# A change to a kernel

A Trainium2 kernel in raw Bass. Each change is traced through the code before it is run; then its result is given, and at the end why.

## The inputs

From the reference program:

~~~python
kernel_name = 'mk_flamingo_gated_d1_seqx_r4_394ff0'
~~~

The reference program's inputs, by name, type and shape:

~~~text
x: float32 [16, 128, 1024]
ctx_4096: float32 [16, 128, 1024]
g_xattn: float32 [1]
g_ffn: float32 [1]
L0_xattn_weight: float32 [128, 128, 3]
L0_ffn_W_res: float32 [16, 1024]
L0_ffn_W_pre: float32 [4, 1024]
L0_ffn_W_post: float32 [4, 1024]
L0_ffn_H_res_base: float32 [4, 4]
L0_ffn_H_pre_base: float32 [4]
L0_ffn_H_post_base: float32 [4]
L0_ffn_gate: float32 [1]
L0_ffn_W_branch: float32 [256, 256]
~~~

## The kernel

This version passes the check below. Parts that the changes do not touch are left out, as marked.

~~~python
from contextlib import ExitStack
import concourse.bass as bass
from concourse import mybir
F32 = mybir.dt.float32
BF16 = mybir.dt.bfloat16
ALU = mybir.AluOpType
ACT = mybir.ActivationFunctionType
AX = mybir.AxisListType
P = 128
TAPS = 3
DOTS = 2
PARTS = 3
LN_EPS = 1e-5
RMS_EPS = 1.1920929e-07
COS_EPS = 1e-8
SINKHORN_ITERS = 50
SINKHORN_TAU = 0.1
def at(b, k=1, plus=0):
    reg, off = b
    return reg * (2 * k) + (off * k + plus)
def exists(b, n):
    return not isinstance(b[0], int) or 0 <= b[1] < n
def reused(b, depth):
    return not isinstance(b[0], int) or b[1] >= depth
# ... lines 25 to 28 left out
def later(b, d):
    return (b[0], b[1] + d)
def group_of(tap, c):
    return (TAPS * c + tap) // P
def build(nc, x, ctx4, g_xattn, g_ffn, weight, w_res, w_pre, w_post, res_base, pre_base, post_base, gate,
          w_branch, out):
    NB, C, T = x.shape
    NS = pre_base.shape[0]
    DC = T // NS
    NL = NS * NS + 2 * NS
    LP = 32
    NCH = T // P
    H = T // 2
    HS = NS // 2
    MIXT = (NS + 1) * HS - 1
    MIXD = NS * HS + 1
# ... lines 45 to 51 stand in the diff
            return stack.enter_context(nc.sbuf_tensor(name, shape, dt))
        def ps(name, shape, dt=F32):
            return stack.enter_context(nc.psum_tensor(name, shape, dt))
        def sem(name):
            return stack.enter_context(nc.semaphore(name))
        ident = sb("ident", [P, P])
# ... lines 58 to 69 left out
        crow = sb("crow", [P, LP])
        wsum = sb("wsum", [P, LP])
        gt = sb("gt", [P, 8])
        xs = [sb(f"xs{s}", [P, T]) for s in range(2)]
        es = [sb(f"es{s}", [P, T]) for s in range(2)]
        sq = [sb(f"sq{s}", [P, T + 2]) for s in range(2)]
        pr = [sb(f"pr{s}", [P, T + 2]) for s in range(2)]
# ... lines 77 to 87 left out
        eps = sb("eps", [P, 1])
# ... lines 89 to 91 left out
        sdx = sb("sdx", [P, 1])
# ... lines 93 to 96 left out
        bn2 = sb("bn2", [P, NB, 2, 6])
        xt = sb("xt", [P, NCH, P])
        lgs = sb("lgs", [P, P])
        keep = sb("keep", [P, NB + 2, T])
        mv = sb("mv", [P, NB, 2])
        raw = sb("raw", [P, NB, LP])
        ve = sb("ve", [P, NB])
        rstd = sb("rstd", [P, NB])
        rms = sb("rms", [P, NB])
        rs = sb("rs", [P, NB])
        mx = sb("mx", [P, NB, 2])
        logit = sb("logit", [P, NB, NL])
        tmp = sb("tmp", [P, NB, NL])
        z = sb("z", [P, NB, NS, NS])
        zm = sb("zm", [P, NB, NS])
        kk = sb("kk", [P, NB, NS, NS])
        kt = sb("kt", [P, NB, NS, NS])
        ssum = sb("ssum", [P, NB, NS])
        av = sb("av", [P, NB, NS])
        bv = sb("bv", [P, NB, NS])
        ln_ = sb("ln_", [P, NB, NS])
        aij = sb("aij", [P, NB, NS * NS])
        hpp = sb("hpp", [P, NB, 2, NS])
        hsum = sb("hsum", [P, NB, 2])
        bias = sb("bias", [P, NB])
        pbias = sb("pbias", [P, NB])
        coefs = sb("coefs", [P, NB, 32])
        dg = [sb(f"dg{s}", [P, MIXT, P]) for s in range(2)]
        dpre = [sb(f"dpre{s}", [P, NS, P]) for s in range(2)]
        xp = sb("xp", [P, DC])
        xpt = sb("xpt", [P, 2, P])
        ya = sb("ya", [P, NB, DC])
        DM = ps("DM", [P, 2, 512])
        ATT = [ps(f"ATT{k}", [P, 512]) for k in range(TAPS)]
        CV = [ps(f"CV{h}", [P, 512]) for h in range(2)]
        XT = ps("XT", [P, 512])
        DT = DM[:, 0]
        RP = DM[0:NCH * 9, 1, 3 * P:3 * P + P // 2].bitcast(BF16)
# ... lines 135 to 143 stand in the diff
        xin = [sem(f"s_xin{s}") for s in range(2)]
        kept = [sem(f"s_kept{s}") for s in range(2)]
        prod = [sem(f"s_prod{e}") for e in range(2)]
        sink = [sem(f"s_sink{e}") for e in range(2)]
        outd = [sem(f"s_outd{s}") for s in range(2)]
# ... lines 149 to 162 stand in the diff
            return keep[:, bass.ds(at(b, 1, 2), 1), j * DC:(j + 1) * DC].rearrange("p a t -> p (a t)")
        def y_of(b):
            return ya[:, bass.ds(at(b), 1), :].rearrange("p a c -> p (a c)")
        def out_of(b, i, n=1):
            return keep[:, bass.ds(at(b), 1), i * DC:(i + n) * DC].rearrange("p a t -> p (a t)")
        @block.sync
        def _(sp):
            def load_e(b):
# ... lines 171 to 177 stand in the diff
                sp.dma_start(xs[b[1] % 2][:], x[bass.ds(at(b), 1)].rearrange("a c t -> (a c) t")
                             ).then_inc(xin[b[1] % 2], 16)
            def keep_x2(b):
                n = ahead(sp, at(b))
                sp.wait_ge(S["x2"], at(b, 2, 2))
                sp.dma_start(keep[:, bass.ds(n + 2, 1), :].rearrange("p a t -> p (a t)"), x2[b[1] % 2][:]
                             ).then_inc(kept[b[1] % 2], 16)
            def step(u):
                if exists(later(u, 3), NB):
                    load_e(later(u, 3))
                keep_x2(u)
                if exists(later(u, 2), NB):
                    load_x(later(u, 2))
# ... lines 191 to 228 left out
        def _(pool):
# ... lines 230 to 240 left out
            for s in range(2):
                pool.memset(sq[s][:, 0:1], 0.0).then_inc(S["padz"], 1)
                pool.memset(sq[s][:, T + 1:T + 2], 0.0).then_inc(S["padz"], 1)
                pool.memset(pr[s][:, 0:1], 0.0).then_inc(S["padz"], 1)
                pool.memset(pr[s][:, T:T + 2], 0.0).then_inc(S["padz"], 1)
            pool.memset(gs[0][:, 0:1], 0.0).then_inc(S["padz"], 1)
            pool.memset(gs[2][:, T - 1:T], 0.0).then_inc(S["padz"], 1)
# ... lines 248 to 254 left out
            pool.memset(fold[:], 0.0).then_inc(S["fld"], 1)
            for g in range(4):
# ... lines 257 to 268 stand in the diff
                pool.wait_ge(S["sims"], at(b, 2, 2))
                if reused(b, 1):
                    pool.wait_ge(S["RP"], at(b))
                pool.tensor_tensor(split[:, :, :, 0], sims[:], one3, ALU.mult).then_inc(S["hi"], 1)
                pool.wait_ge(S["hi"], at(b, 1, 1))
                pool.tensor_tensor(rest[:], sims[:], split[:, :, :, 0], ALU.subtract).then_inc(S["res"], 1)
                pool.wait_ge(S["res"], at(b, 1, 1))
                pool.tensor_tensor(split[:, :, :, 1], rest[:], one3, ALU.mult).then_inc(S["mid"], 1)
# ... lines 277 to 318 stand in the diff
            act.wait_ge(S["ident"], 3)
            act.activation(ident_b[:], ident[:], ACT.Copy).then_inc(S["con"], 1)
            act.wait_ge(S["crs"], 1)
            act.activation(gt[:, 0:2], crow[:, 24:26], ACT.Tanh).then_inc(S["tan"], 1)
            act.activation(gt[:, 4:5], crow[:, 26:27], ACT.Exp, scale=-1.0).then_inc(S["tan"], 1)
            def square(b):
                s = b[1] % 2
                act.wait_ge(ein[s], at((b[0], b[1] // 2 * 2), 8, 16))
                if reused(b, 2):
                    act.wait_ge(S["dots"], at(b, 1, -1))
                act.activation(sq[s][:, 1:T + 1], es[s][:], ACT.Square).then_inc(S["sq"], 1)
            def dots_out(b):
                act.wait_ge(S["dots"], at(b, 1, 1))
# ... lines 332 to 352 left out
            def xt_out(b, h):
                act.wait_ge(S["XT"], at(b, 2, 1 + h))
                if h == 0 and reused(b, 1):
                    act.wait_ge(S["LGP"], at(b))
                act.activation(xt[:, 4 * h:4 * h + 4, :], XT[:].rearrange("p (a c) -> p a c", a=4), ACT.Copy
                               ).then_inc(S["xt"], 1)
            def lgp_out(b):
                act.wait_ge(S["LGP"], at(b, 1, 1))
                act.activation(lgs[:], LGP, ACT.Copy).then_inc(S["lgs"], 1)
            def rr_out(b):
                act.wait_ge(S["RP"], at(b, 1, 1))
                if reused(b, 2):
                    act.wait_ge(S["att"], at(b, 6, -6))
                act.activation(rr[b[1] % 2][:], RP, ACT.Copy).then_inc(S["rr"], 1)
            def lg_out(b):
# ... lines 368 to 406 stand in the diff
                for j in range(NS):
                    act.activation(dpre[b[1] % 2][:, j, :], ident[:], ACT.Copy, scale=coef(b, 20 + j)
                                   ).then_inc(S["dpre"], 1)
            def pre_out(b):
# ... lines 411 to 417 stand in the diff
                act.activation(xpt[:], XT[:, 0:2 * P].rearrange("p (a c) -> p a c", a=2), ACT.Copy
                               ).then_inc(S["xpt"], 1)
            def y_out(b):
                act.wait_ge(S["y"], at(b, 1, 1))
                act.activation(y_of(b), DT[:, 0:DC], ACT.Copy).then_inc(S["ysb"], 1)
            def ystep(b):
                pre_out(b)
                branch_out(b)
                if exists(later(b, 2), NB):
                    pre_diagonals(later(b, 2))
                y_out(b)
            act.wait_ge(S["cpre"], 1)
            pre_diagonals((0, 0))
# ... lines 431 to 449 stand in the diff
                    act.wait_ge(S["mixt"], at(b, HS, -HS))
                for i in range(HS):
                    act.activation(out_of(b, i), x2_of(b, 0), ACT.Identity, bias=coef(b, 24 + i),
                                   scale=coef(b, (NS + 1) * i)).then_inc(S["som"], 1)
            def mix_out(b, n):
# ... lines 455 to 476 stand in the diff
            pe.wait_ge(S["cdma"], 6 * 16)
            pe.matmul(XT[:, 0:27], ones[0:1, :], row[0:1, 0:27], start=True, stop=True).then_inc(S["cro"], 1)
            pe.wait_ge(S["wnat"], 16)
            wv = w_nat[:].rearrange("o (c k) -> o k c", k=TAPS)
            for k in range(TAPS):
                pe.transpose(CV[0][:, k * P:(k + 1) * P], wv[:, k, :], ident[:]).then_inc(S["wgt"], 1)
            def logit_weights():
                pe.wait_ge(S["wl1"], 64)
                pe.wait_ge(S["crs"], 1)
                for j in range(NCH):
                    pe.transpose(XT[:, 64 + j * LP:64 + (j + 1) * LP], wl_nat[:, j * P:(j + 1) * P],
                                 ident[0:LP, 0:LP]).then_inc(S["wlt"], 1)
            def logit_weight_sums():
                pe.wait_ge(S["wlc"], 1)
                for j in range(NCH):
                    i = pe.matmul(XT[:, 0:LP], ones[:], wl[:, j, :], start=(j == 0), stop=(j == NCH - 1))
                i.then_inc(S["wlt"], 1)
# ... lines 494 to 500 stand in the diff
                    for q in range(4):
                        i = pe.matmul(DT[32 * q:32 * q + 32, 0:QW + 2], unit[:, m, :],
                                      src[s][:, q * QW:(q + 1) * QW + 2], start=(m == 0),
                                      stop=(m == DOTS - 1), tile_position=(0, 32 * q))
                i.then_inc(S["dots"], 1)
# ... lines 506 to 537 left out
            def x2_turn(b, h):
# ... lines 539 to 549 left out
                i.then_inc(S["XT"], 1)
            def logits(b):
                pe.wait_ge(S["xt"], at(b, 2, 2))
                for r in range(2):
                    for g in range(4):
                        j = 4 * r + g
                        i = pe.matmul(LGP[32 * g:32 * g + 32, :], wl[:, j, :], xt[:, j, :], start=(r == 0),
                                      stop=(r == 1), tile_position=(0, 32 * g))
                i.then_inc(S["LGP"], 1)
            def logits_turn(b):
                pe.wait_ge(S["lgs"], at(b, 1, 1))
# ... lines 561 to 567 stand in the diff
                        spread(t, 0, k)
                if exists(l, NB):
                    x2_turn(l, 0)
                if exists(n, NB):
                    dots(n)
                if exists(l, NB):
                    x2_turn(l, 1)
                if exists(t, NB):
                    spread(t, 1, 0)
                    conv(t, 0, 0)
                if exists(n, NB):
                    dots_turn(n)
                if exists(t, NB):
                    for k in range(1, TAPS):
                        spread(t, 1, k)
                        conv(t, 0, k)
                if exists(l, NB):
                    logits(l)
                if first(t):
                    logit_weights()
                if exists(t, NB):
                    conv(t, 1, 0)
                    conv(t, 1, 1)
                if exists(n, NB):
                    sims_turn(n)
                if exists(t, NB):
                    conv(t, 1, 2)
                if first(t):
                    logit_weight_sums()
                if exists(l, NB):
                    logits_turn(l)
# ... lines 599 to 604 left out
            def pre(b):
                s = b[1] % 2
                pe.wait_ge(S["dpre"], at(b, NS, NS))
# ... lines 608 to 614 stand in the diff
                pe.wait_ge(S["pre"], at(b, 1, 1))
                if reused(b, 1):
                    pe.wait_ge(S["xpt"], at(b))
                for r in range(2):
                    i = pe.transpose(XT[:, r * P:(r + 1) * P], xp[:, r * P:(r + 1) * P], ident[:])
                i.then_inc(S["xpT"], 1)
            def branch(b):
                pe.wait_ge(S["xpt"], at(b, 1, 1))
                if reused(b, 1):
                    pe.wait_ge(S["ysb"], at(b))
                for r in range(2):
                    i = pe.matmul(DT[:, 0:DC], xpt[:, r, :], wb[:, r, :], start=(r == 0), stop=(r == 1))
                i.then_inc(S["y"], 1)
            def ystep(b):
                pre_turn(b)
                if exists(later(b, 1), NB):
                    pre(later(b, 1))
                branch(b)
            for s in range(2):
                pe.wait_ge(kept[s], 16 * NB // 2)
# ... lines 635 to 649 stand in the diff
                for j in range(last + 1):
# ... lines 651 to 667 stand in the diff
            for k in range(TAPS):
                edges = [min(c for c in range(C) if group_of(k, c) == g) for g in range(3)] + [C]
# ... lines 670 to 675 left out
            dve.tensor_copy(crow[:, 0:27], XT[:, 0:27]).then_inc(S["crs"], 1)
            dve.wait_ge(S["tan"], 2)
            dve.wait_ge(S["wgt"], 3)
            dve.tensor_scalar(wg[:].rearrange("p k o -> p (k o)"), CV[0][:, 0:TAPS * P], gt[:, 0:1], None,
                              ALU.mult).then_inc(S["wgv"], 1)
# ... lines 681 to 694 left out
            def scale_x(b, h, k):
                s = b[1] % 2
                lo, hi = h * H, (h + 1) * H
# ... lines 698 to 738 left out
            def residual(b, h):
                s = b[1] % 2
                dve.wait_ge(S["conv"], at(b, 6, 3 * h + 3))
                if h == 0 and reused(b, 2):
                    dve.wait_ge(kept[s], at((b[0], b[1] // 2 * 2), 8))
                    dve.wait_ge(S["XT"], at(b, 2, -2))
                dve.tensor_tensor(x2[s][:, h * H:(h + 1) * H], CV[h][:], xs[s][:, h * H:(h + 1) * H], ALU.add
                                  ).then_inc(S["x2"], 1)
            def stats_x2(b, h):
                s = b[1] % 2
# ... lines 749 to 767 stand in the diff
                    cosines(n)
                if exists(t, NB):
                    scale_x(t, 1, 2)
                if first(t):
# ... lines 772 to 877 stand in the diff
                elif j == 1:
                    dve.wait_ge(S["som"], at(b, HS, i + 1))
                else:
                    dve.wait_ge(S["mixd"], at(b, MIXD, HS * (j - 2) + i + 1))
                o = out_of(b, i)
# ... lines 883 to 903 stand in the diff
_OUTS = [((16, 128, 1024), 'float32')]
def kernel(**inputs):
# ... lines 906 to 915 left out
    for i, (shape, dtype) in enumerate(_OUTS):
# ... lines 917 to 922 left out
~~~

## The check

Each version is built for the chip and then run in the instruction-level simulator with its race detector on. The run must end, and the outputs must be finite and agree with the reference within bounds. A version can fail by a data race, a semaphore race, a deadlock, NaN or inf, wrong values, a read of memory that it has not written, or a refusal by the build. The simulator fills memory that was never written with NaN and refuses most reads of bytes that still belong to an earlier tile.

## Change 1, to the kernel above

~~~diff
--- before.py
+++ after.py
@@ -45,7 +45,11 @@
     HB = NB // 2
     halves = (slice(0, HB), slice(HB, NB))
     HALFWAY = SINKHORN_ITERS // 2
+    PA = HALFWAY // (HB - 2)
+    PM = HALFWAY // HB
+    FIRST = HB + 2
     QW = T // 4
+    assert PA * (HB - 2) == HALFWAY - 1 == PM * HB
     assert NS == 4 and C == P and H == 512 and NB % 2 == 0 and DC == 2 * P
     with ExitStack() as stack:
         def sb(name, shape, dt=F32):
@@ -135,9 +139,10 @@
         LGP = XT[:, 0:P]
         LG = XT[:, 0:LP]
         MB = [CV, ATT[0:2]]
+        PB = [ATT[2], DM[:, 1]]
         names = """wlz cdma ident unit pick sel wnat wl1 wlt wlc wgt cro crs tan tanv wgv fld padz con
             sq pr dots dsb dT nm nq inv ww sims hi res mid split RP rr att g sumx mvx ssq sdx rsx ws conv x2
-            bn2 mv XT xt LGP lgs LG raw v1 a1 v2 ch
+            bn2 mv XT xt LGP lgs LG raw ch ve rstd rms rs z kk hpp lnab cmix
             cpre dpre xpm pre xpT xpt y ysb seen mixd som dg mixt mixo"""
         S = {n: sem("s_" + n) for n in names.split()}
         ein = [sem(f"s_ein{s}") for s in range(2)]
@@ -149,14 +154,45 @@
         block = stack.enter_context(nc.Block())
         def last(t):
             return isinstance(t[0], int) and t[1] == NB
-        def steps(eng, step):
+        def nothing(t, k):
+            pass
+        def steps(eng, step, setup=nothing, iteration=nothing):
             for t in range(-2, 2):
                 step((0, t))
-            with eng.Fori(1, NB // 2 - 1) as i:
+            with eng.Fori(1, HB // 2) as i:
                 step((i, 0))
                 step((i, 1))
-            for t in range(NB - 2, NB + 1):
-                step((0, t))
+            step((0, HB))
+            step((0, HB + 1), setup)
+            with eng.Fori(FIRST // 2, NB // 2 - 1) as i:
+                step((i, 0), iteration)
+                step((i, 1), iteration)
+            step((0, NB - 2), iteration)
+            step((0, NB - 1), iteration)
+            step((0, NB))
+        def msteps(eng, mstep):
+            for t in range(0, 2):
+                mstep((0, t), True)
+            with eng.Fori(1, HB // 2 - 1) as i:
+                mstep((i, 0), True)
+                mstep((i, 1), True)
+            for t in range(HB - 2, HB):
+                mstep((0, t), True)
+            with eng.Fori(HB // 2, NB // 2 - 1) as i:
+                mstep((i, 0), False)
+                mstep((i, 1), False)
+            for t in range(NB - 2, NB):
+                mstep((0, t), False)
+        def half_a(t, k):
+            final = isinstance(t[0], int) and t[1] == NB - 1
+            if k >= 2 * (PA + final):
+                return None
+            return at(t, PA, k // 2 - PA * FIRST), k % 2
+        def half_m(t, k):
+            start = isinstance(t[0], int) and t[1] == 0
+            if k >= 2 * (PM + start):
+                return None
+            return at(t, PM, HALFWAY + 1 - start + k // 2), k % 2
         def coef(b, c, n=1):
             return coefs[:, bass.ds(at(b), 1), c:c + n].rearrange("p a l -> p (a l)")
         def x2_of(b, j):
@@ -171,7 +207,7 @@
                 n = ahead(sp, at(b))
                 if reused(b, 2):
                     sp.wait_ge(S["sq"], at(b, 1, -1))
-                    sp.wait_ge(S["pr"], at(b, 1, -1))
+                    sp.wait_ge(S["pr"], at(b, 4, -4))
                 sp.dma_start(es[b[1] % 2][:], ctx4[bass.ds(n, 1)].rearrange("a c t -> (a c) t")
                              ).then_inc(ein[b[1] % 2], 16)
             def load_x(b):
@@ -257,12 +293,14 @@
                 pool.wait_ge(S["fld"], g + 1)
                 pool.affine_select(out=fold[:], in_=fold[:], compare_op=ALU.not_equal, fill=1.0, base=-32 * g,
                                    pattern=[[-1, LP]], channel_multiplier=1).then_inc(S["fld"], 1)
-            def products(b):
-                s = b[1] % 2
-                pool.wait_ge(ein[s], at((b[0], b[1] // 2 * 2), 8, 16))
-                if reused(b, 2):
-                    pool.wait_ge(S["dots"], at(b, 1, -1))
-                pool.tensor_tensor(pr[s][:, 1:T], es[s][:, 1:T], es[s][:, 0:T - 1], ALU.mult
+            def products(b, q):
+                s = b[1] % 2
+                if q == 0:
+                    pool.wait_ge(ein[s], at((b[0], b[1] // 2 * 2), 8, 16))
+                    if reused(b, 2):
+                        pool.wait_ge(S["dots"], at(b, 1, -1))
+                lo, hi = max(q * QW, 1), (q + 1) * QW
+                pool.tensor_tensor(pr[s][:, lo:hi], es[s][:, lo:hi], es[s][:, lo - 1:hi - 1], ALU.mult
                                    ).then_inc(S["pr"], 1)
             one3 = ones[:, 0:3 * NCH].rearrange("p (q m) -> p q m", m=3)
             def split3(b):
@@ -277,42 +315,68 @@
                 pool.wait_ge(S["mid"], at(b, 1, 1))
                 pool.tensor_tensor(split[:, :, :, 2], rest[:], split[:, :, :, 1], ALU.subtract
                                    ).then_inc(S["split"], 1)
-            def step(t):
-                if exists(later(t, 2), NB):
-                    products(later(t, 2))
+            def multiply(i, n, e):
+                hs = halves[e]
+                v = (bv, av)[n][:, hs]
+                pool.wait_ge(sink[e], i * 4 + (2 * n + 1))
+                pool.tensor_tensor(kt[:, hs], kk[:, hs], v.unsqueeze(2 + n).broadcast_to([P, HB, NS, NS]),
+                                   ALU.mult).then_inc(prod[e], 1)
+            def multiply_a(t, k):
+                h = half_a(t, k)
+                if h:
+                    multiply(*h, 0)
+            def step(t, beside=nothing):
+                for q in range(4):
+                    beside(t, q)
+                    if exists(later(t, 2), NB):
+                        products(later(t, 2), q)
+                beside(t, 4)
+                beside(t, 5)
                 if exists(later(t, 1), NB):
                     split3(later(t, 1))
-            steps(pool, step)
-            pool.wait_ge(S["a1"], 5)
-            def multiply(i):
-                for n in range(2):
-                    for e, hs in enumerate(halves):
-                        v = (bv, av)[n][:, hs]
-                        v = v.unsqueeze(2 + n).broadcast_to([P, HB, NS, NS])
-                        if n or not isinstance(i, int) or i:
-                            pool.wait_ge(sink[e], i * 4 + 2 * n)
-                        pool.tensor_tensor(kt[:, hs], kk[:, hs], v, ALU.mult).then_inc(prod[e], 1)
-            def run(start, end, unroll):
-                with pool.Fori(start, end, unroll) as i:
-                    for u in range(unroll):
-                        multiply(i + u)
-            multiply(0)
-            run(1, HALFWAY, 4)
-            pool.wait_ge(S["a1"], 8)
-            multiply(HALFWAY)
-            run(HALFWAY + 1, SINKHORN_ITERS, 4)
-            pool.wait_ge(S["v1"], 6)
-            def diagonals(b):
-                if reused(b, 2):
+                for k in range(6, 10):
+                    beside(t, k)
+            steps(pool, step, nothing, multiply_a)
+            pool.wait_ge(S["kk"], 3)
+            with pool.Fori(0, HALFWAY, 5) as i:
+                for u in range(5):
+                    for n in range(2):
+                        multiply(i + (HALFWAY + u), n, 0)
+                        multiply(i + u, n, 1)
+            pool.wait_ge(S["cmix"], 1)
+            def diagonals(b, c):
+                if c == 0 and reused(b, 2):
                     pool.wait_ge(S["mixt"], at(b, HS, -HS))
-                pool.tensor_tensor(dg[b[1] % 2][:], ident[:].unsqueeze(1).broadcast_to([P, MIXT, P]),
-                                   coef(b, HS * (NS + 1), MIXT).unsqueeze(2).broadcast_to([P, MIXT, P]), ALU.mult
-                                   ).then_inc(S["dg"], 1)
-            diagonals((0, 0))
-            diagonals((0, 1))
-            with pool.Fori(1, NB // 2) as i:
-                diagonals((i, 0))
-                diagonals((i, 1))
+                pool.tensor_tensor(dg[b[1] % 2][:, 3 * c:3 * c + 3], ident[:].unsqueeze(1).broadcast_to([P, 3, P]),
+                                   coef(b, HS * (NS + 1) + 3 * c, 3).unsqueeze(2).broadcast_to([P, 3, P]),
+                                   ALU.mult).then_inc(S["dg"], 1)
+            def mstep(t):
+                n = later(t, 1)
+                for k in range(3):
+                    multiply(*half_m(t, k), 1)
+                for c in range(3):
+                    multiply(*half_m(t, 3 + c), 1)
+                    if exists(n, HB):
+                        diagonals(n, c)
+                for k in (6, 7):
+                    if half_m(t, k):
+                        multiply(*half_m(t, k), 1)
+            for c in range(3):
+                diagonals((0, 0), c)
+            pool.wait_ge(S["kk"], 4)
+            for t in range(0, 2):
+                mstep((0, t))
+            with pool.Fori(1, HB // 2 - 1) as i:
+                mstep((i, 0))
+                mstep((i, 1))
+            for t in range(HB - 2, HB):
+                mstep((0, t))
+            pool.wait_ge(S["cmix"], 2)
+            with pool.Fori(HB // 2, NB // 2) as i:
+                for c in range(3):
+                    diagonals((i, 0), c)
+                for c in range(3):
+                    diagonals((i, 1), c)
         @block.scalar
         def _(act):
             act.wait_ge(S["unit"], 2 + DOTS)
@@ -368,39 +432,61 @@
                 act.wait_ge(S["LG"], at(b, 1, 1))
                 act.activation(raw[:, bass.ds(at(b), 1), :].rearrange("p a l -> p (a l)"), LG, ACT.Copy
                                ).then_inc(S["raw"], 1)
-            def step(t):
+            def setup(t, k):
+                sinkhorn_start(0, k)
+            def sinkhorn_start(e, k):
+                hs = halves[e]
+                if k == 0:
+                    act.wait_ge(S["ve"], e + 1)
+                    act.activation(rstd[:, hs], ve[:, hs], ACT.Sqrt).then_inc(S["rstd"], 1)
+                if k == 1:
+                    act.wait_ge(S["rms"], e + 1)
+                    act.activation(rs[:, hs], rms[:, hs], ACT.Sqrt).then_inc(S["rs"], 1)
+                if k == 2:
+                    act.wait_ge(S["z"], e + 1)
+                    act.activation(kk[:, hs], z[:, hs], ACT.Exp).then_inc(S["kk"], 1)
+                    act.activation(bv[:, hs], zm[:, hs], ACT.Exp).then_inc(sink[e], 1)
+                if k == 2 and e == 0:
+                    act.activation(gt[:, 7:8], eps[:], ACT.Sqrt)
+            def step(t, beside=nothing):
                 f, n, l = later(t, 2), later(t, 1), later(t, -1)
                 if exists(l, NB):
                     xt_out(l, 0)
                 if exists(f, NB):
                     square(f)
                 if first(n):
-                    act.activation(sdx[:], eps[:], ACT.Sqrt)
+                    act.activation(gt[:, 7:8], eps[:], ACT.Sqrt)
+                beside(t, 0)
                 if exists(n, NB):
                     dots_out(n)
                 if exists(l, NB):
                     xt_out(l, 1)
+                beside(t, 1)
                 if exists(n, NB):
                     sqrt_sims(n)
                     mean_x(n)
                     deviation_x(n)
                 if last(t):
-                    act.wait_ge(S["v1"], 1)
-                    act.activation(rstd[:], ve[:], ACT.Sqrt).then_inc(S["a1"], 1)
+                    sinkhorn_start(1, 0)
                 if exists(l, NB):
                     lgp_out(l)
                 if exists(n, NB):
                     rr_out(n)
                 if last(t):
-                    act.wait_ge(S["v1"], 2)
-                    act.activation(rs[:], rms[:], ACT.Sqrt).then_inc(S["a1"], 1)
+                    sinkhorn_start(1, 1)
                 if exists(l, NB):
                     lg_out(l)
-            steps(act, step)
-            act.wait_ge(S["v1"], 3)
-            act.activation(hpp[:], hpp[:], ACT.Exp).then_inc(S["a1"], 1)
-            act.activation(kk[:], z[:], ACT.Exp).then_inc(S["a1"], 1)
-            act.activation(bv[:], zm[:], ACT.Exp).then_inc(S["a1"], 1)
+                beside(t, 2)
+            steps(act, step, setup)
+            def logarithms(e, its):
+                act.wait_ge(sink[e], 1 + 4 * its)
+                act.activation(ln_[:, halves[e]], bv[:, halves[e]], ACT.Ln).then_inc(S["lnab"], 1)
+                act.activation(av[:, halves[e]], av[:, halves[e]], ACT.Ln).then_inc(S["lnab"], 1)
+            logarithms(0, HALFWAY)
+            act.wait_ge(S["z"], 2)
+            act.activation(kk[:, halves[0]], z[:, halves[0]], ACT.Exp).then_inc(S["kk"], 1)
+            sinkhorn_start(1, 2)
+            act.activation(hpp[:], hpp[:], ACT.Exp).then_inc(S["hpp"], 1)
             def pre_diagonals(b):
                 if reused(b, 2):
                     act.wait_ge(S["xpm"], at(b, 1, -1))
@@ -411,7 +497,7 @@
                 act.wait_ge(S["xpm"], at(b, 1, 1))
                 if reused(b, 1):
                     act.wait_ge(S["xpT"], at(b))
-                act.activation(xp[:], CV[b[1] % 2][:, 0:DC], ACT.Identity, bias=coef(b, 28)
+                act.activation(xp[:], PB[b[1] % 2][:, 0:DC], ACT.Identity, bias=coef(b, 28)
                                ).then_inc(S["pre"], 1)
             def branch_out(b):
                 act.wait_ge(S["xpT"], at(b, 1, 1))
@@ -431,19 +517,9 @@
             pre_diagonals((0, 1))
             ystep((0, 0))
             ystep((0, 1))
-            with act.Fori(1, NB // 4) as i:
+            with act.Fori(1, HB // 2) as i:
                 ystep((i, 0))
                 ystep((i, 1))
-            act.wait_ge(S["v1"], 4)
-            act.activation(av[:], av[:], ACT.Ln).then_inc(S["a1"], 1)
-            act.activation(ln_[:], bv[:], ACT.Ln).then_inc(S["a1"], 1)
-            act.wait_ge(S["v1"], 5)
-            act.activation(kk[:], z[:], ACT.Exp).then_inc(S["a1"], 1)
-            with act.Fori(NB // 4, NB // 2 - 1) as i:
-                ystep((i, 0))
-                ystep((i, 1))
-            ystep((0, NB - 2))
-            ystep((0, NB - 1))
             def start_streams(b):
                 if reused(b, 2):
                     act.wait_ge(S["mixd"], at(b, MIXD, -MIXD))
@@ -455,22 +531,29 @@
                 act.wait_ge(S["mixt"], at(b, HS, HS - n))
                 act.activation(out_of(b, HS + n), MB[n][b[1] % 2][:, 0:DC], ACT.Identity,
                                bias=coef(b, 24 + HS + n)).then_inc(S["mixo"], 1)
-            def mstep(t):
+            def mstep(t, early):
+                if early:
+                    pre_out(later(t, HB))
                 mix_out(t, 1)
+                if early and t[1] == HB - 1:
+                    act.wait_ge(S["cmix"], 2)
                 if exists(later(t, 1), NB):
                     start_streams(later(t, 1))
+                if early:
+                    branch_out(later(t, HB))
                 mix_out(t, 0)
+                if early:
+                    if exists(later(t, HB + 2), NB):
+                        pre_diagonals(later(t, HB + 2))
+                    y_out(later(t, HB))
+            logarithms(1, HALFWAY)
             act.wait_ge(kept[0], 16 * NB // 2)
             act.wait_ge(kept[1], 16 * NB // 2)
-            act.wait_ge(S["v1"], 6)
+            act.wait_ge(S["cmix"], 1)
             start_streams((0, 0))
-            for t in range(0, 2):
-                mstep((0, t))
-            with act.Fori(1, NB // 2 - 1) as i:
-                mstep((i, 0))
-                mstep((i, 1))
-            for t in range(NB - 2, NB):
-                mstep((0, t))
+            act.wait_ge(S["z"], 3)
+            act.activation(kk[:, halves[1]], z[:, halves[1]], ACT.Exp).then_inc(S["kk"], 1)
+            msteps(act, mstep)
         @block.tensor
         def _(pe):
             pe.wait_ge(S["ident"], 3)
@@ -494,7 +577,7 @@
             def dots(b):
                 s = b[1] % 2
                 pe.wait_ge(S["sq"], at(b, 1, 1))
-                pe.wait_ge(S["pr"], at(b, 1, 1))
+                pe.wait_ge(S["pr"], at(b, 4, 4))
                 if reused(b, 1):
                     pe.wait_ge(S["sims"], at(b, 2))
                 for m, src in enumerate((sq, pr)):
@@ -561,7 +644,7 @@
                 if reused(b, 1):
                     pe.wait_ge(S["raw"], at(b))
                 pe.matmul(LG, lgs[:], fold[:], start=True, stop=True).then_inc(S["LG"], 1)
-            def step(t):
+            def step(t, beside=nothing):
                 n, l = later(t, 1), later(t, -1)
                 if exists(t, NB):
                     for k in range(TAPS):
@@ -608,7 +691,7 @@
                 if reused(b, 2):
                     pe.wait_ge(S["pre"], at(b, 1, -1))
                 for j in range(NS):
-                    i = pe.matmul(CV[s][:, 0:DC], dpre[s][:, j, :], x2_of(b, j), start=(j == 0),
+                    i = pe.matmul(PB[s][:, 0:DC], dpre[s][:, j, :], x2_of(b, j), start=(j == 0),
                                   stop=(j == NS - 1))
                 i.then_inc(S["xpm"], 1)
             def pre_turn(b):
@@ -635,15 +718,13 @@
             pre((0, 0))
             ystep((0, 0))
             ystep((0, 1))
-            with pe.Fori(1, NB // 2 - 1) as i:
+            with pe.Fori(1, HB // 2) as i:
                 ystep((i, 0))
                 ystep((i, 1))
-            ystep((0, NB - 2))
-            ystep((0, NB - 1))
             def mix(b, n):
                 s = b[1] % 2
                 if n == 1:
-                    pe.wait_ge(S["dg"], at(b, 1, 1))
+                    pe.wait_ge(S["dg"], at(b, 3, 3))
                 if reused(b, 2):
                     pe.wait_ge(S["mixo"], at(b, HS, -HS - n))
                 last = NS - n
@@ -651,17 +732,17 @@
                     i = pe.matmul(MB[n][s][:, 0:DC], dg[s][:, n * (NS + 1) + j, :],
                                   x2_of(b, j) if j < NS else y_of(b), start=(j == 0), stop=(j == last))
                 i.then_inc(S["mixt"], 1)
-            def mstep(t):
+            def mstep(t, early):
                 mix(t, 1)
+                if early:
+                    pre_turn(later(t, HB))
                 mix(t, 0)
-            pe.wait_ge(S["ysb"], NB)
-            for t in range(0, 2):
-                mstep((0, t))
-            with pe.Fori(1, NB // 2 - 1) as i:
-                mstep((i, 0))
-                mstep((i, 1))
-            for t in range(NB - 2, NB):
-                mstep((0, t))
+                if early:
+                    if exists(later(t, HB + 1), NB):
+                        pre(later(t, HB + 1))
+                    branch(later(t, HB))
+            pe.wait_ge(S["ysb"], HB)
+            msteps(pe, mstep)
         @block.vector
         def _(dve):
             dve.wait_ge(S["pick"], 3)
@@ -749,19 +830,22 @@
                 dve.wait_ge(S["x2"], at(b, 2, 1 + h))
                 dve.bn_stats(bn2[:, bass.ds(at(b), 1), h, :].rearrange("p a l -> p (a l)"),
                              x2[s][:, h * H:(h + 1) * H]).then_inc(S["bn2"], 1)
-            def step(t):
+            def step(t, beside=nothing):
                 n, l = later(t, 1), later(t, -1)
-                if exists(t, NB):
-                    for k in range(TAPS):
+                for k in range(TAPS):
+                    if exists(t, NB):
                         scale_x(t, 0, k)
+                    beside(t, k)
                 if exists(l, NB):
                     stats_x2(l, 1)
                 if exists(t, NB):
                     scale_x(t, 1, 0)
+                beside(t, 3)
                 if exists(n, NB):
                     norms(n)
                 if exists(t, NB):
                     scale_x(t, 1, 1)
+                beside(t, 4)
                 if exists(n, NB):
                     norms2(n)
                     norms3(n)
@@ -772,106 +856,141 @@
                     logit_weights()
                 if exists(t, NB):
                     residual(t, 0)
+                beside(t, 5)
                 if exists(n, NB):
                     scale_w(n)
                 if exists(t, NB):
                     stats_x2(t, 0)
+                beside(t, 6)
+                if exists(t, NB):
                     residual(t, 1)
+                for k in range(7, 10):
+                    beside(t, k)
                 if first(t):
                     logit_weight_sums()
-            steps(dve, step)
             ch = [0]
             def link(ins):
                 ch[0] += 1
                 ins.then_inc(S["ch"], 1)
                 dve.wait_ge(S["ch"], ch[0])
-            def wide(a, n):
-                return a.unsqueeze(2).broadcast_to([P, NB, n])
-            dve.wait_ge(S["bn2"], 2 * NB)
-            for b in range(NB):
-                dve.bn_aggr(mv[:, b, :], bn2[:, b]).then_inc(S["mv"], 1)
-            dve.wait_ge(S["mv"], NB)
+            def wide(a, hs, n):
+                return a[:, hs].unsqueeze(2).broadcast_to([P, hs.stop - hs.start, n])
+            def over_j(a, hs):
+                return a[:, hs].unsqueeze(3).broadcast_to([P, hs.stop - hs.start, NS, NS])
+            def over_i(a, hs):
+                return a[:, hs].unsqueeze(2).broadcast_to([P, hs.stop - hs.start, NS, NS])
             mean, var = mv[:, :, 0], mv[:, :, 1]
-            dve.tensor_scalar(ve[:], var, LN_EPS, None, ALU.add).then_inc(S["v1"], 1)
-            dve.wait_ge(S["a1"], 1)
-            link(dve.reciprocal(rstd[:], rstd[:]))
-            link(dve.tensor_tensor(rms[:], rstd[:], rstd[:], ALU.mult))
-            link(dve.tensor_tensor(rms[:], rms[:], var, ALU.mult))
-            link(dve.tensor_scalar(rms[:], rms[:], RMS_EPS, None, ALU.add))
-            dve.sem_inc(S["v1"], 1)
-            link(dve.tensor_tensor(tmp[:], wsum[:, 0:NL].unsqueeze(1).broadcast_to([P, NB, NL]),
-                                   wide(mean, NL), ALU.mult))
-            dve.wait_ge(S["raw"], NB)
-            link(dve.tensor_tensor(tmp[:], raw[:, :, 0:NL], tmp[:], ALU.subtract))
-            dve.wait_ge(S["a1"], 2)
-            link(dve.reciprocal(rs[:], rs[:]))
-            link(dve.tensor_tensor(rs[:], rs[:], rstd[:], ALU.mult))
-            link(dve.tensor_tensor(tmp[:], tmp[:], wide(rs[:], NL), ALU.mult))
-            link(dve.tensor_tensor(logit[:], tmp[:], crow[:, 0:NL].unsqueeze(1).broadcast_to([P, NB, NL]),
-                                   ALU.add))
-            pp = logit[:, :, 16:24].rearrange("p b (w n) -> p b w n", w=2)
-            link(dve.tensor_reduce(mx[:], pp, AX.X, ALU.max))
-            link(dve.tensor_tensor(hpp[:], pp, mx[:].unsqueeze(3).broadcast_to([P, NB, 2, NS]), ALU.subtract))
-            link(dve.tensor_scalar(z[:].rearrange("p b i j -> p b (i j)"), logit[:, :, 0:16], 1.0 / SINKHORN_TAU,
-                                   None, ALU.mult))
-            link(dve.tensor_reduce(zm[:], z[:], AX.X, ALU.max))
-            link(dve.tensor_tensor(z[:], z[:], zm[:].unsqueeze(3).broadcast_to([P, NB, NS, NS]), ALU.subtract))
-            link(dve.tensor_reduce(zm[:], z[:].rearrange("p b i j -> p b j i"), AX.X, ALU.max))
-            link(dve.tensor_tensor(z[:], z[:], zm[:].unsqueeze(2).broadcast_to([P, NB, NS, NS]), ALU.subtract))
-            dve.sem_inc(S["v1"], 1)
-            dve.wait_ge(S["a1"], 5)
-            link(dve.tensor_reduce(hsum[:], hpp[:], AX.X, ALU.add))
-            link(dve.reciprocal(hsum[:], hsum[:]))
-            link(dve.tensor_tensor(hpp[:], hpp[:], hsum[:].unsqueeze(3).broadcast_to([P, NB, 2, NS]), ALU.mult))
             c5 = coefs[:, :, 0:20].rearrange("p b (i j) -> p b i j", i=NS)
-            link(dve.tensor_tensor(coefs[:, :, 20:24], hpp[:, :, 0, :], wide(rstd[:], NS), ALU.mult))
-            link(dve.tensor_reduce(pbias[:], coefs[:, :, 20:24], AX.X, ALU.add))
-            link(dve.tensor_tensor(pbias[:], pbias[:], mean, ALU.mult))
-            link(dve.tensor_scalar(coefs[:, :, 28], pbias[:], -1.0, None, ALU.mult))
-            dve.sem_inc(S["cpre"], 1)
+            def variances(e):
+                hs = halves[e]
+                dve.wait_ge(S["bn2"], 2 * hs.stop)
+                for b in range(hs.start, hs.stop):
+                    dve.bn_aggr(mv[:, b, :], bn2[:, b]).then_inc(S["mv"], 1)
+                dve.wait_ge(S["mv"], hs.stop)
+                dve.tensor_scalar(ve[:, hs], var[:, hs], LN_EPS, None, ALU.add).then_inc(S["ve"], 1)
+            def squares(e):
+                hs = halves[e]
+                dve.wait_ge(S["rstd"], e + 1)
+                link(dve.reciprocal(rstd[:, hs], rstd[:, hs]))
+                link(dve.tensor_tensor(rms[:, hs], rstd[:, hs], rstd[:, hs], ALU.mult))
+                link(dve.tensor_tensor(rms[:, hs], rms[:, hs], var[:, hs], ALU.mult))
+                dve.tensor_scalar(rms[:, hs], rms[:, hs], RMS_EPS, None, ALU.add).then_inc(S["rms"], 1)
+            def logits(e):
+                hs = halves[e]
+                shape = [P, HB, NL]
+                link(dve.tensor_tensor(tmp[:, hs], wsum[:, 0:NL].unsqueeze(1).broadcast_to(shape),
+                                       wide(mean, hs, NL), ALU.mult))
+                dve.wait_ge(S["raw"], hs.stop)
+                link(dve.tensor_tensor(tmp[:, hs], raw[:, hs, 0:NL], tmp[:, hs], ALU.subtract))
+                dve.wait_ge(S["rs"], e + 1)
+                link(dve.reciprocal(rs[:, hs], rs[:, hs]))
+                link(dve.tensor_tensor(rs[:, hs], rs[:, hs], rstd[:, hs], ALU.mult))
+                link(dve.tensor_tensor(tmp[:, hs], tmp[:, hs], wide(rs, hs, NL), ALU.mult))
+                link(dve.tensor_tensor(logit[:, hs], tmp[:, hs], crow[:, 0:NL].unsqueeze(1).broadcast_to(shape),
+                                       ALU.add))
+            def exponents(e):
+                hs = halves[e]
+                zh, zmh = z[:, hs], zm[:, hs]
+                link(dve.tensor_scalar(zh.rearrange("p b i j -> p b (i j)"), logit[:, hs, 0:16],
+                                       1.0 / SINKHORN_TAU, None, ALU.mult))
+                link(dve.tensor_reduce(zmh, zh, AX.X, ALU.max))
+                link(dve.tensor_tensor(zh, zh, over_j(zm, hs), ALU.subtract))
+                link(dve.tensor_reduce(zmh, zh.rearrange("p b i j -> p b j i"), AX.X, ALU.max))
+                dve.tensor_tensor(zh, zh, over_i(zm, hs), ALU.subtract).then_inc(S["z"], 1)
+            def setup(t, k):
+                if k == 0:
+                    variances(0)
+                if k == 3:
+                    squares(0)
+                if k == 5:
+                    logits(0)
+                if k == 6:
+                    exponents(0)
             def total(i, n, e):
                 dve.wait_ge(prod[e], i * 2 + (n + 1))
                 w = kt[:, halves[e]]
                 dve.tensor_reduce(ssum[:, halves[e]], w.rearrange("p b i j -> p b j i") if n else w, AX.X,
                                   ALU.add).then_inc(sink[e], 1)
             def invert(i, n, e):
-                dve.wait_ge(sink[e], i * 4 + (2 * n + 1))
+                dve.wait_ge(sink[e], i * 4 + (2 * n + 2))
                 dve.reciprocal((av, bv)[n][:, halves[e]], ssum[:, halves[e]]).then_inc(sink[e], 1)
-            def iterate(i):
-                for n in range(2):
-                    for e in range(2):
-                        total(i, n, e)
-                        invert(i, n, e)
-            def run(start, end):
-                iterate(start)
-                with dve.Fori(start + 1, end, 4) as i:
-                    for u in range(4):
-                        iterate(i + u)
-                for e in range(2):
-                    dve.wait_ge(sink[e], 4 * end)
-            run(0, HALFWAY)
-            dve.sem_inc(S["v1"], 1)
+            def iterate_a(t, k):
+                h = half_a(t, k)
+                if h:
+                    total(*h, 0)
+                    invert(*h, 0)
+            def absorb(e):
+                hs = halves[e]
+                dve.wait_ge(S["lnab"], 2 * e + 2)
+                link(dve.tensor_tensor(z[:, hs], z[:, hs], over_j(av, hs), ALU.add))
+                dve.memset(bv[:, hs], 1.0).then_inc(S["ch"], 1)
+                ch[0] += 1
+                dve.tensor_tensor(z[:, hs], z[:, hs], over_i(ln_, hs), ALU.add).then_inc(S["z"], 1)
+            def mix_coefficients(e):
+                hs = halves[e]
+                ah = aij[:, hs]
+                a4 = ah.rearrange("p b (i j) -> p b i j", i=NS)
+                dve.wait_ge(sink[e], 1 + 4 * SINKHORN_ITERS)
+                link(dve.tensor_tensor(kt[:, hs], kk[:, hs], over_j(av, hs), ALU.mult))
+                link(dve.tensor_tensor(a4, kt[:, hs], over_i(bv, hs), ALU.mult))
+                link(dve.tensor_scalar(ah, ah, gt[:, 2:3], None, ALU.mult))
+                link(dve.tensor_scalar(aij[:, hs, 0:16:5], aij[:, hs, 0:16:5], gt[:, 3:4], None, ALU.add))
+                link(dve.tensor_tensor(ah, ah, wide(rs, hs, 16), ALU.mult))
+                link(dve.tensor_reduce(zm[:, hs], a4, AX.X, ALU.add))
+                link(dve.tensor_tensor(zm[:, hs], zm[:, hs], wide(mean, hs, NS), ALU.mult))
+                link(dve.tensor_scalar(coefs[:, hs, 24:28], zm[:, hs], -1.0, None, ALU.mult))
+                link(dve.tensor_copy(c5[:, hs, :, 0:NS], a4))
+                dve.tensor_scalar(coefs[:, hs, 0:20:6], aij[:, hs, 0:16:5], 1.0, None, ALU.add
+                                  ).then_inc(S["cmix"], 1)
+            steps(dve, step, setup, iterate_a)
+            every = slice(0, NB)
+            variances(1)
+            squares(1)
+            logits(1)
+            pp = logit[:, :, 16:24].rearrange("p b (w n) -> p b w n", w=2)
+            link(dve.tensor_reduce(mx[:], pp, AX.X, ALU.max))
+            link(dve.tensor_tensor(hpp[:], pp, mx[:].unsqueeze(3).broadcast_to([P, NB, 2, NS]), ALU.subtract))
+            absorb(0)
+            exponents(1)
+            dve.wait_ge(S["hpp"], 1)
+            link(dve.tensor_reduce(hsum[:], hpp[:], AX.X, ALU.add))
+            link(dve.reciprocal(hsum[:], hsum[:]))
+            link(dve.tensor_tensor(hpp[:], hpp[:], hsum[:].unsqueeze(3).broadcast_to([P, NB, 2, NS]), ALU.mult))
+            link(dve.tensor_tensor(coefs[:, :, 20:24], hpp[:, :, 0, :], wide(rstd, every, NS), ALU.mult))
+            link(dve.tensor_reduce(pbias[:], coefs[:, :, 20:24], AX.X, ALU.add))
+            link(dve.tensor_tensor(pbias[:], pbias[:], mean, ALU.mult))
             link(dve.tensor_scalar(c5[:, :, :, NS], hpp[:, :, 1, :], gt[:, 1:2], None, ALU.mult))
             link(dve.tensor_scalar(rs[:], rstd[:], gt[:, 1:2], None, ALU.mult))
-            dve.wait_ge(S["a1"], 7)
-            link(dve.tensor_tensor(z[:], z[:], av[:].unsqueeze(3).broadcast_to([P, NB, NS, NS]), ALU.add))
-            link(dve.tensor_tensor(z[:], z[:], ln_[:].unsqueeze(2).broadcast_to([P, NB, NS, NS]), ALU.add))
-            link(dve.memset(bv[:], 1.0))
-            dve.sem_inc(S["v1"], 1)
-            dve.wait_ge(S["a1"], 8)
-            run(HALFWAY, SINKHORN_ITERS)
-            A4 = aij[:].rearrange("p b (i j) -> p b i j", i=NS)
-            link(dve.tensor_tensor(kt[:], kk[:], av[:].unsqueeze(3).broadcast_to([P, NB, NS, NS]), ALU.mult))
-            link(dve.tensor_tensor(A4, kt[:], bv[:].unsqueeze(2).broadcast_to([P, NB, NS, NS]), ALU.mult))
-            link(dve.tensor_scalar(aij[:], aij[:], gt[:, 2:3], None, ALU.mult))
-            link(dve.tensor_scalar(aij[:, :, 0:16:5], aij[:, :, 0:16:5], gt[:, 3:4], None, ALU.add))
-            link(dve.tensor_tensor(aij[:], aij[:], wide(rs[:], 16), ALU.mult))
-            link(dve.tensor_reduce(zm[:], A4, AX.X, ALU.add))
-            link(dve.tensor_tensor(zm[:], zm[:], wide(mean, NS), ALU.mult))
-            link(dve.tensor_scalar(coefs[:, :, 24:28], zm[:], -1.0, None, ALU.mult))
-            link(dve.tensor_copy(c5[:, :, :, 0:NS], A4))
-            link(dve.tensor_scalar(coefs[:, :, 0:20:6], aij[:, :, 0:16:5], 1.0, None, ALU.add))
-            dve.sem_inc(S["v1"], 1)
+            dve.tensor_scalar(coefs[:, :, 28], pbias[:], -1.0, None, ALU.mult).then_inc(S["cpre"], 1)
+            with dve.Fori(0, HALFWAY, 5) as i:
+                for u in range(5):
+                    for n in range(2):
+                        total(i + (HALFWAY + u), n, 0)
+                        invert(i + (HALFWAY + u), n, 0)
+                        total(i + u, n, 1)
+                        invert(i + u, n, 1)
+            mix_coefficients(0)
+            absorb(1)
             def mix(b, i, j):
                 if i > HS:
                     dve.wait_ge(S["mixo"], at(b, HS, 1))
@@ -883,21 +1002,34 @@
                 src = x2_of(b, j) if j < NS else y_of(b)
                 dve.scalar_tensor_tensor(out=o, in0=src, scalar=coef(b, (NS + 1) * i + j), in1=o,
                                          op0=ALU.mult, op1=ALU.add).then_inc(S["mixd"], 1)
-            def mstep(t):
-                for j in range(1, NS + 1):
-                    for i in range(HS):
-                        mix(t, i, j)
+            def mstep(t, early):
+                def beside(k):
+                    if early and half_m(t, k):
+                        total(*half_m(t, k), 1)
+                        invert(*half_m(t, k), 1)
+                mix(t, 0, 1)
+                mix(t, 1, 1)
+                beside(0)
+                mix(t, 0, 2)
+                beside(1)
+                mix(t, 1, 2)
+                mix(t, 0, 3)
+                beside(2)
+                mix(t, 1, 3)
+                beside(3)
+                mix(t, 0, NS)
+                mix(t, 1, NS)
+                beside(4)
                 mix(t, HS + 1, NS)
+                for k in range(5, 8):
+                    beside(k)
+                if early and t[1] == HB - 1:
+                    mix_coefficients(1)
+                    dve.wait_ge(S["ysb"], NB)
             for s in range(2):
                 dve.wait_ge(kept[s], 16 * NB // 2)
-            dve.wait_ge(S["ysb"], NB)
-            for t in range(0, 2):
-                mstep((0, t))
-            with dve.Fori(1, NB // 2 - 1) as i:
-                mstep((i, 0))
-                mstep((i, 1))
-            for t in range(NB - 2, NB):
-                mstep((0, t))
+            dve.wait_ge(S["ysb"], HB)
+            msteps(dve, mstep)
     return nc
 _INS = ['x', 'ctx_4096', 'g_xattn', 'g_ffn', 'L0_xattn_weight', 'L0_ffn_W_res', 'L0_ffn_W_pre', 'L0_ffn_W_post',
         'L0_ffn_H_res_base', 'L0_ffn_H_pre_base', 'L0_ffn_H_post_base', 'L0_ffn_gate', 'L0_ffn_W_branch']
~~~

### Trace

1. Hunks in order.
   - Constants `PA`, `PM`, `FIRST` and their assert.
   - PSUM `PB = [ATT[2], DM[:, 1]]`. Semaphores `v1`, `a1`, `v2` go; `ve rstd rms rs z kk hpp lnab cmix` come.
   - `steps` gets `setup` and `iteration` callbacks; `msteps`, `half_a`, `half_m` are new.
   - sync: the `pr` wait becomes 4 per item.
   - Pool: `products` in quarters, `multiply` per half, `diagonals` in thirds, a new `mstep`.
   - Scalar: `sinkhorn_start`, `logarithms`, `gt[:, 7:8]` as the dummy Sqrt output, `PB` in `pre_out`, a merged `mstep`.
   - Tensor: `pr` and `dg` counts, `PB`, the merged `mstep`.
   - Vector: the tail split into per-half functions over `mv, ve, rstd, rms, rs, tmp, logit, z, zm, kt, aij, coefs`, woven into `step` and `mstep`.

2. Constants. NB is 16 from `_OUTS`, so HB = 8, HALFWAY = 25, PA = 25 // 6 = 4, PM = 25 // 8 = 3, FIRST = 10. The assert reads 4*6 = 24 == 24 == 3*8 and holds.

3. Does `steps` visit every item once? It visits -2..1, then i = 1..3 gives 2..7, then 8, then 9 with `setup`, then i = 5, 6 gives 10..13, then 14, 15, 16. All are there.

4. `half_a`: `at(t, PA, k // 2 - PA * FIRST)`. At (5, 0) this is 5*8 - 40 = 0, giving iterations 0..3. At (6, 1) it is 48 + 4 - 40 = 12. At (0, 14) it is 16. At (0, 15) `final` lets k reach 9, giving 20..24. That is 25 iterations. `half_m` at t = 0 has start = 1 and begins at 25, with four iterations 25..28; t = 1 begins at 3 + 26 = 29; t = 7 begins at 47 and ends at 49. Both sequences are gap-free.

5. `sink` counting. Scalar's Exp into `bv` gives 1; each iteration adds total, invert, total, invert. `multiply` waits 4i+1 and 4i+3, `invert` waits 4i+2 and 4i+4. After 25 iterations the value is 101, which is `1 + 4 * its` in `logarithms`. After 50 it is 201, as in `mix_coefficients`. The removed `i == 0` exception is replaced by the seed increment.

6. Quartered `pr`: lo..hi is 1..256, 256..512, 512..768, 768..1024, all inside `pr[s][:, 1:T]`. Waits became `at(b, 4, 4)` and `at(b, 4, -4)`, so four increments per item agree. Likewise `dg` rises by 3 per item with `at(b, 3, 3)`, and MIXT = 5*2 - 1 = 9 planes is three thirds. These counts close.

7. `setup` at t = 9. Vector's `variances(0)` waits bn2 >= 16; items 0..7 finish with `stats_x2(l, 1)` at t = 8, so it can proceed. `logits(0)` waits raw >= 8; `lg_out(7)` runs at t = 8. Scalar gives `rstd` at beside 0 and `rs` at beside 1, while Vector needs them at k = 3 and k = 5. Scalar's last call waits z >= 1, given by `exponents(0)` at Vector's k = 6. No cycle appears in the printed lines; spread and the sims parts are left out.

8. At t >= 10, could Pool's multiply block `split3` in a cycle? Pool's k = 5 needs Vector's invert of k = 4, which stands before `norms2` and the sims work. Vector's k = 5 needs Pool's k = 5, issued before `split3`. Pool's k = 6 comes after `split3`, whose sims Vector makes before its own k = 5. This closes.

9. Now the values of `S["z"]`. Its incrementing lines are the end of `exponents(e)` and the end of `absorb(e)`, both Vector. Vector's order is: `exponents(0)` in setup, z = 1; after the steps, `variances(1)`, `squares(1)`, `logits(1)`, the `hpp` subtract, `absorb(0)`, z = 2; `exponents(1)`, z = 3; later, after the second Sinkhorn loop, `absorb(1)`, z = 4.

10. Scalar's waits on it. `sinkhorn_start(0, 2)` waits z >= 1: correct for `exponents(0)`. After `logarithms(0, HALFWAY)` comes `act.wait_ge(S["z"], 2)`: correct for `absorb(0)`, before `kk[:, halves[0]]`. Next, `sinkhorn_start(1, 2)` executes `act.wait_ge(S["z"], e + 1)`, that is z >= 2. It then reads `z[:, hs]` and `zm[:, hs]` of halves[1].

11. Does some other wait cover `exponents(1)`? Between the z >= 2 wait and the Exp of halves[1] stands only the Exp of halves[0] on Scalar itself. `S["kk"]` is raised by Scalar and `S["ve"]`, `S["rms"]` for e = 1 are earlier in Vector's stream. `exponents(1)` issues after `absorb(0)`, so none of its five instructions is ordered with Scalar's reads. The value 2 is already present from `absorb(0)`, so the wait adds nothing.

12. What follows from it: Vector writes `z` of halves[1] by `tensor_scalar`, then `zm` by reduce, then `z`, `zm`, `z` again, with semaphore links between them, while Scalar is released after `absorb(0)` and needs one short Exp first. The Trainium skill describes the engines as independent streams ordered only by semaphores, with unsynchronised access to the same memory a real hazard. So Scalar's `kk[:, halves[1]]` may be made from unshifted, half-shifted or unwritten `z`. Overlap with five linked Vector instructions is very likely; a read before the first write is a second possibility.

13. The late counterpart. Scalar waits z >= 3 before the second `kk[:, halves[1]]` Exp, but the increment of `absorb(1)` is the fourth. Value 3 comes from `exponents(1)`, so this Exp too is unordered with `absorb(1)`'s two adds into `z`. It also overwrites `kk` of halves[1] with only `logarithms(1)`'s sink wait before it, which does cover the first-half readers.

14. Are the halves[0] accesses safe? `bv` of halves[0] is set to 1.0 in `absorb(0)` before the z increment, and Pool waits kk >= 3 before multiplying, which follows Scalar's z >= 2. `hpp` Exp follows the subtract, which is linked before `absorb(0)`. Closed.

15. `PB` and operands. `pre` writes ATT[2] and DM bank 1, while MB uses CV and ATT[0:2], so `mix` and `pre` have separate banks; the branch product stays in DM bank 0. `gt[:, 7:8]` lies inside an 8-column tile. Pool's new operands are SBUF tiles, with no PSUM.

16. Weighing: the index arithmetic, sink counts and bank split hold, but two waits on `z` are one short, because `absorb(0)` takes the value that `sinkhorn_start(1, 2)` expects. The first met is Scalar's Exp on the second half against `exponents(1)`, unordered on every schedule. The forecast is a data race on `z` and `zm`; a never-written read or wrong values is less likely to be reported first.

Verdict before the run: it fails with a data race (chance of passing: 4 in 100).

### Result

The version failed with a data race.

~~~text
RaceCondition: Single-core race (core 0)
READ(z) without proper synchronization with prior op WRITE(z) which is DVE instruction #437, but this READ is only synchronized with DVE instructions through #436.
Prior Instruction I-4733 : DVE TensorScalarPtr out=[dt.float32@z_set+128:[[256, 128], [1, 128]]] in=[dt.float32@logit_set+192:[[384, 128], [24, 8], [1, 16]], 10] op0=AluOpType.mult reverse0=False op1=AluOpType.bypass reverse1=False apply_transpose=False is_tensor_scalar_addr=False is_scalar_tensor_tensor=False is_tensor_tensor_scan=False negate_second_output=False  update:S[s_ch]++1
Current Instruction I-1392 : ACT Activation wait:S[s_z]>=2 out=[dt.float32@kk_set+128:[[256, 128], [1, 128]]] in=[dt.float32@z_set+128:[[256, 128], [1, 128]], 0, 1, 0] func=ActivationFunctionType.Exp  update:S[s_kk]++1
  F
~~~

## Trying a fix

Steps 10 to 12 found it: the READ is the second-half Exp, waiting `s_z>=2`; the WRITE is DVE #437, first instruction of `exponents(1)`, while the wait reaches #436, the end of `absorb(0)`. Step 13's wait for 3 has the same slip.

~~~diff
--- before.py
+++ after.py
@@ -444,5 +444,5 @@
                     act.activation(rs[:, hs], rms[:, hs], ACT.Sqrt).then_inc(S["rs"], 1)
                 if k == 2:
-                    act.wait_ge(S["z"], e + 1)
+                    act.wait_ge(S["z"], 2 * e + 1)
                     act.activation(kk[:, hs], z[:, hs], ACT.Exp).then_inc(S["kk"], 1)
                     act.activation(bv[:, hs], zm[:, hs], ACT.Exp).then_inc(sink[e], 1)
@@ -552,5 +552,5 @@
             act.wait_ge(S["cmix"], 1)
             start_streams((0, 0))
-            act.wait_ge(S["z"], 3)
+            act.wait_ge(S["z"], 4)
             act.activation(kk[:, halves[1]], z[:, halves[1]], ACT.Exp).then_inc(S["kk"], 1)
             msteps(act, mstep)
~~~

The waits become 1, 2, 3 and 4, matching `exponents(0)`, `absorb(0)`, `exponents(1)` and `absorb(1)` in Vector order. Neither stronger wait closes a cycle: `exponents(1)` needs nothing further from Scalar, and `absorb(1)` needs only `logarithms(1)`, issued before the wait for 4. The main risk is another fault hidden in the merged `mstep` or in left-out lines; the printed counts of `mixt`, `mixo`, `mixd`, `dg` and `kk` agree. Chance of passing: 88 in 100.

The patched version passed the check.

The run confirms waits of 1, 3 and 4 around the 2 that was already right; the patched version was not run on a chip. The patch cures both races and gives up the unsafe overlap of Scalar's second-half Exps with the Vector writes. The wait for 4 was not tested alone. The forecast's "needs only `logarithms(1)`" is too narrow: `absorb(1)` also stands behind the second Sinkhorn loop and `mix_coefficients(0)`.

## Why change 1 failed

The deciding rule is that a wait on a shared counter covers only the producers up to its value: where such a wait is all that orders a read of a half's data, it must reach an increment that shows complete the last write which that read depends on. Before the change one `exponents`-like chain and one absorb chain served all items, each followed by its own `dve.sem_inc(S["v1"], 1)`, and Scalar waited for 3 and for 5 in that order.

A chip could read wrong values here: the Trainium skill's overview says engines synchronize only through semaphores and unsynchronized access to the same memory is a real hazard (not run).

The trace in hindsight. Steps 9 to 11 decided it. The message calls the write the prior op and reports the missing order, so step 12's second possibility, a read before the first write, is not what was reported. Step 13's second fault never showed in a message of its own; it rests on the code, and the patched version mends it too.

False: step 13, "only `logarithms(1)`'s sink wait before it": `cmix`, `kept` and z waits also stand between.

Step 7 rested partly on left-out lines, as it says. Step 6's counts stand unchanged in the patched version, which passed.

To carry over. When one semaphore's work is split into halves and a second kind of producer also raises it, list every increment in the producer's order and recompute each wait's value, rather than using the half's index plus one.
